# A change to a kernel

A Trainium2 kernel in raw Bass. Each change is traced through the code before it is run; then its result is given, and at the end why.

## The inputs

The reference program's inputs, by name, type and shape:

~~~text
x: float32 [2, 1024, 512]
ctx_1024: float32 [2, 2048, 512]
g_xattn: float32 [1]
g_ffn: float32 [1]
L0_xattn_cos: float32 [2048, 32]
L0_xattn_sin: float32 [2048, 32]
L0_xattn_ln_lat_g: float32 [512]
L0_xattn_ln_lat_b: float32 [512]
L0_xattn_ln_ctx_g: float32 [512]
L0_xattn_ln_ctx_b: float32 [512]
L0_xattn_Wq: float32 [512, 1024]
L0_xattn_Wkv: float32 [512, 2048]
L0_xattn_Wo: float32 [1024, 512]
L0_xattn_bo: float32 [512]
L0_ffn_rhs: float32 [512, 512]
~~~

## The kernel

This version passes the check below. Parts that the changes do not touch are left out, as marked.

~~~python
from contextlib import ExitStack
import concourse.bass as bass
from concourse import mybir
F32 = mybir.dt.float32
F32R = mybir.dt.float32r
BF16 = mybir.dt.bfloat16
ALU = mybir.AluOpType
ACT = mybir.ActivationFunctionType
AX = mybir.AxisListType
P = 128
BATCH = 2
NQ = 1024
NS = 2048
DIM = 512
HEADS = 16
DHEAD = 64
HALF = DHEAD // 2
INNER = HEADS * DHEAD
KT = DIM // P
CH = 512
CT = CH // P
QCH = BATCH * NQ // CH
CCH = BATCH * NS // CH
QUADS = HEADS // 4
PAIRS = HEADS // 2
ALLPAIRS = BATCH * PAIRS
STEPS = NS // P
OT = INNER // P
EPS = 1e-5
SCALE = DHEAD**-0.5
# ... lines 31 to 34 left out
def flamingo_kernel(
    nc: bass.Bass,
    x: bass.AP,
    context: bass.AP,
    g_xattn: bass.AP,
    g_ffn: bass.AP,
    cos_t: bass.AP,
    sin_t: bass.AP,
    affines: bass.AP,
    wq: bass.AP,
    wkv: bass.AP,
    wo: bass.AP,
    bo: bass.AP,
    rhs_t: bass.AP,
    out: bass.AP,
):
    q_scr = nc.dram_tensor("q_scr", (BATCH, INNER, 2, NQ), F32, kind="Internal").ap()
    k_scr = nc.dram_tensor("k_scr", (BATCH, QUADS, 4, P, NS), F32, kind="Internal").ap()
    v_scr = nc.dram_tensor("v_scr", (BATCH * NS, INNER), F32, kind="Internal").ap()
    sum_scr = nc.dram_tensor("sum_scr", (ALLPAIRS, 2, NQ), F32, kind="Internal").ap()
    rec_scr = nc.dram_tensor("rec_scr", (ALLPAIRS, 2, NQ), F32, kind="Internal").ap()
    o_scr = nc.dram_tensor("o_scr", (BATCH, INNER, NQ), F32, kind="Internal").ap()
    with ExitStack() as ctx:
        sb, _, sem = tools(nc, ctx)
        ident = sb("ident", [P, P])
        ident_bf = sb("ident_bf", [P, P], BF16)
        ones = sb("ones", [P, P])
        eps_col = sb("eps_col", [P, 1])
        gates = sb("gates", [P, 2])
        gate_tanh = sb("gate_tanh", [P, 2])
        with ExitStack() as early:
            esb, _, _ = tools(nc, early)
            w_stage = esb("w_stage", [P, 2, 2048])
# ... lines 68 to 85 stand in the diff
        with ExitStack() as stage:
            projections(nc, stage, x, context, cos_t, sin_t, affines, wq, wkv, q_scr, k_scr, v_scr,
                        ident, ident_bf, ones, eps_col, g_xattn, g_ffn, gates, gate_tanh, w_stage, raw, tok, load_pair,
                        v_stored)
        with ExitStack() as scratch:
            ssb, _, _ = tools(nc, scratch)
            rhs_raw = ssb("rhs_raw", [P, KT, DIM])
# ... lines 93 to 99 stand in the diff
                      rhs_raw, rhs_int, diag, bo_row, o_scr, ident, ident_bf, ones)
# ... lines 101 to 107 stand in the diff
        self.wo_lo = sb("wo_lo", [P, OT, DIM], F32R)
# ... lines 109 to 116 stand in the diff
        self.rec_sq = sb("rec_sq", [P, 2, NQ // P])
        self.o_loaded = [sem(f"o_loaded{i}") for i in range(2)]
        self.o_hi_made = sem("o_hi_made3")
        self.sum_copied = sem("sum_copied")
        self.sum_stored = sem("sum_stored")
        self.sum_in = sem("sum_in")
        self.rec_made = sem("rec_made")
        self.rec_stored = sem("rec_stored")
        self.rec_in = sem("rec_in")
        self.o_copied = sem("o_copied")
        self.o_made = sem("o_made")
        self.o_stored = sem("o_stored")
class PairEnds:
    def __init__(self, late, sum_scr, rec_scr, o_scr):
        self.late, self.sum_scr, self.rec_scr, self.o_scr = late, sum_scr, rec_scr, o_scr
    def store_sums(self, sp, n):
        late = self.late
        sp.wait_ge(late.sum_copied, n + 1)
        sp.dma_start(self.sum_scr[n], late.sum_row[0:P:DHEAD, :]).then_inc(late.sum_stored, 16)
    def load_sums(self, sp, n):
        late = self.late
# ... lines 138 to 141 left out
        late = self.late
# ... lines 143 to 145 left out
    def load_reciprocals(self, sp, n):
        late = self.late
        sp.wait_ge(late.rec_stored, 16 * (n + 1))
        for a in range(2):
            sp.dma_start(late.recip[a * DHEAD:(a + 1) * DHEAD, :],
                         self.rec_scr[n, a:a + 1, :].broadcast_to((DHEAD, NQ))).then_inc(late.rec_in, 16)
# ... lines 152 to 154 left out
    def store_output(self, sp, n, b, pair):
        late = self.late
        sp.wait_ge(late.o_made, 2 * (n + 1))
        sp.dma_start(self.o_scr[b, bass.ds(pair * P, P), :], late.o_out[:, :]).then_inc(late.o_stored, 16)
    def reciprocals(self, dve, n):
        late = self.late
        dve.wait_ge(late.sum_in, 16 * (n + 1))
        if not isinstance(n, int) or n >= 1:
            dve.wait_ge(late.rec_stored, 16 * n)
        dve.reciprocal(late.rec_sq[:, :, :], late.sum_sq[:, :, :]).then_inc(late.rec_made, 1)
    def normalise(self, eng, n, half):
        late = self.late
        cols = slice(half * NQ // 2, (half + 1) * NQ // 2)
        if half == 0:
            eng.wait_ge(late.rec_in, 32 * (n + 1))
            eng.wait_ge(late.o_copied, n + 1)
            if not isinstance(n, int) or n >= 1:
                eng.wait_ge(late.o_stored, 16 * n)
        eng.tensor_tensor(late.o_out[:, cols], late.o_raw[:, cols], late.recip[:, cols], ALU.mult
                          ).then_inc(late.o_made, 1)
def tools(nc, ctx):
    def sb(name, shape, dt=F32):
        return ctx.enter_context(nc.sbuf_tensor(name, shape, dt))
    def ps(name, shape, dt=F32):
        return ctx.enter_context(nc.psum_tensor(name, shape, dt))
    def sem(name):
        return ctx.enter_context(nc.semaphore(name))
    return sb, ps, sem
def split_product(pe, acc, stationary, moving, waits=((), (), ())):
    terms = [(s, m) for a, b in ((0, 0), (1, 0), (0, 1))
             for s, m in zip(stationary[a], moving[b], strict=True)]
    for n, (s, m) in enumerate(terms):
# ... lines 187 to 189 left out
        last = pe.matmul(acc, s, m, start=(n == 0), stop=(n == len(terms) - 1))
    return last
def projections(nc, ctx, x, context, cos_t, sin_t, affines, wq, wkv, q_scr, k_scr, v_scr,
                ident, ident_bf, ones, eps_col, g_xattn, g_ffn, gates, gate_tanh, w_stage, raw, tok, load_pair,
                v_stored):
    sb, ps, sem = tools(nc, ctx)
    WST = 2
    gains = sb("gains", [P, 4, KT])
    moments = sb("moments", [P, CT, 6])
# ... lines 199 to 201 left out
    meanvar = sb("meanvar", [P, CT, 2])
    std = sb("std", [P, CT])
    rstd = sb("rstd", [P, CT])
# ... lines 205 to 215 left out
    v_out = sb("v_out", [P, CT, INNER])
# ... lines 217 to 224 left out
    proj_ps = ps("proj_ps", [P, 4, CH])
    turn_ps = ps("turn_ps", [P, KT, CH])
    consts_set = sem("consts_set")
    ident_set = sem("ident_set")
    gains_in = sem("gains_in")
    gates_in = sem("gates_in")
    raw_in = [sem(f"raw_in{i}") for i in range(2)]
    rope_in = [sem(f"rope_in{i}") for i in range(2)]
    stage_in = [sem(f"stage_in{i}") for i in range(WST)]
# ... lines 234 to 240 stand in the diff
    rstd_made = sem("rstd_made")
    normed = sem("normed")
    front_moments_made = sem("front_moments_made")
    front_meanvar_made = sem("front_meanvar_made")
# ... lines 245 to 254 stand in the diff
    tok_lo_made = sem("tok_lo_made")
    q_summed = sem("q_summed")
    q_hi_made = sem("q_hi_made")
    q_lo_made = sem("q_lo_made")
    q_stored = [sem(f"q_stored{i}") for i in range(QSLOT)]
    v_summed = sem("v_summed")
# ... lines 261 to 266 left out
    k_lo_made = sem("k_lo_made")
    k_stored = [sem(f"k_stored{i}") for i in range(2)]
    MT = INNER // P
    IN_TURN = [(what, j) for j in range(QUADS) for what in "kv"]
    K_AHEAD = IN_TURN[:5] + [("k", 3), ("v", 2), ("v", 3)]
    def banks(what, j, order):
# ... lines 273 to 278 stand in the diff
        if isinstance(n, int) and n < QCH + 2:
            eng.wait_ge(q_summed, MT * (n - 1))
        else:
            eng.wait_ge(k_summed, QUADS * (n - QCH - 1))
    block = ctx.enter_context(nc.Block())
    @block.sync
    def _(sp):
        def load_chunk(n, slot, src):
            if not isinstance(n, int) or n >= 2:
                sp.wait_ge(turned, KT * (n - 1))
            sp.dma_start(raw[:, slot, :, :], src.rearrange("(t p) d -> p t d", p=P)).then_inc(raw_in[slot], 16)
        def load_rope(c, slot, s0):
            if not isinstance(c, int) or c >= 2:
                sp.wait_ge(k_rotated, 2 * QUADS * (c - 1))
            for f, table in enumerate((cos_t, sin_t)):
                for j in range(4):
                    sp.dma_start(rope[j * HALF:(j + 1) * HALF, slot, f, :],
                                 table[:, bass.ds(s0, CH)]).then_inc(rope_in[slot], 16)
        def load_stage(w):
# ... lines 298 to 309 left out
            else:
                row = (w - 2) * P
                for k in range(2):
                    sp.dma_start(w_stage[:, s, k * INNER:(k + 1) * INNER],
                                 wkv[row:row + P, k * INNER:(k + 1) * INNER]).then_inc(stage_in[s], 16)
        def store_q(n, m):
            g = MT * n + m
            s = g % QSLOT
            b, c0 = n * CH // NQ, n * CH % NQ
            for part, made, t in ((0, q_hi_made, q_hi), (1, q_lo_made, q_lo)):
                sp.wait_ge(made, g + 1)
                sp.dma_start(q_scr[b, m * P:(m + 1) * P, part, c0:c0 + CH],
# ... lines 322 to 331 stand in the diff
        load_chunk(1, 1, chunk_rows(1))
        load_stage(2)
        load_stage(3)
        for n in range(QCH):
            for m in range(MT):
                store_q(n, m)
# ... lines 338 to 343 left out
        def store_v(c, t, tok0):
            sp.wait_ge(v_copied, CT * c + t + 1)
            sp.dma_start(v_scr[bass.ds(tok0 + t * P, P), :], v_out[:, t, :]).then_inc(v_stored[t], 16)
        def store_k(c, quad, b, s0, part):
            s = quad % 2
            made, t = ((k_hi_made, k_hi), (k_lo_made, k_lo))[part]
            sp.wait_ge(made, QUADS * c + quad + 1)
            for half in range(2):
                sp.dma_start(k_scr[b, quad, 2 * part + half, :, bass.ds(s0, CH)],
                             t[:, s, half, :].bitcast(F32)).then_inc(k_stored[s], 16)
        def context_chunk(c, slot, ahead, order=IN_TURN):
            b, s0, tok0 = sp.snap(c // 4), sp.snap((c % 4) * CH), sp.snap(c * CH)
            for what, j in order:
# ... lines 357 to 365 left out
                if j == 2 and ahead:
                    load_chunk(c + QCH + 2, slot, context[bass.ds(tok0 + 2 * CH, CH), :])
# ... lines 368 to 375 left out
        for s in range(CT):
# ... lines 377 to 379 left out
        sp.wait_ge(turned, KT * (QCH + CCH))
# ... lines 381 to 388 left out
    def _(pool):
        pool.memset(ident[:, :], 0.0).then_inc(consts_set, 1)
# ... lines 391 to 395 left out
        for m in (ident, ident_bf):
# ... lines 397 to 406 left out
    def _(act):
        def split_weight(w):
            s = w % WST
            act.wait_ge(stage_in[s], 32 * (w // WST + 1))
            dst = wq_hi[:, w, :, :] if w < 2 else wkv_hi[:, w - 2, :]
            act.activation(dst, w_stage[:, s, :], ACT.Copy).then_inc(w_hi_made, 1)
# ... lines 413 to 419 stand in the diff
            which = 0 if isinstance(n, int) and n < QCH else 2
            if not isinstance(n, int) or n >= 1:
                act.wait_ge(tok_lo_made, n)
            for k in range(KT):
                act.wait_ge(turned, KT * n + k + 1)
                act.activation(tok[:, k, :], turn_ps[:, k, :], ACT.Identity, bias=gains[:, which + 1, k:k + 1],
                               scale=gains[:, which, k:k + 1]).then_inc(affine_made, 1)
        act.dma_start(gates[:, 0:1], g_xattn.broadcast_to((P, 1))).then_inc(gates_in, 16)
# ... lines 428 to 435 stand in the diff
        split_weight(1)
        for n in range(QCH):
            for m in range(MT):
                g = MT * n + m
                act.wait_ge(q_summed, g + 1)
                if g >= QSLOT:
                    act.wait_ge(q_stored[g % QSLOT], 32 * (g // QSLOT))
                act.activation(q_hi[:, g % QSLOT, :], proj_ps[:, g % 4, :], ACT.Copy).then_inc(q_hi_made, 1)
                if (n, m) == (0, 0):
                    sqrt(1)
                if m == 6 and n + 2 <= QCH:
                    sqrt(n + 2)
# ... lines 448 to 451 left out
        def context_chunk(c, slot, ahead, order=IN_TURN):
            if ahead:
                sqrt(c + QCH + 1)
            for what, j in order:
                if what == "k":
                    if isinstance(c, int) and c == 0 and j == 0:
# ... lines 458 to 461 left out
                    if not (isinstance(c, int) and c == 0 and j < 2):
# ... lines 463 to 465 left out
                act.wait_ge(v_summed, CT * c + j + 1)
                if not (isinstance(c, int) and c == 0):
# ... lines 468 to 474 left out
                context_chunk(2 * i + 2 - slot, slot, True)
        act.wait_ge(gates_in, 32)
        act.activation(gate_tanh[:, :], gates[:, :], ACT.Tanh)
        act.activation(warm[:, 1:2], eps_col[:, :], ACT.Exp)
        context_chunk(CCH - 1, 1, False, K_AHEAD)
    @block.vector
# ... lines 481 to 494 stand in the diff
            last.then_inc(meanvar_made, 1)
        def chunk_turn(n):
# ... lines 497 to 505 stand in the diff
            last.then_inc(normed, 1)
        def tok_split(n, slot):
            slot_read(dve, n)
            for half in range(2):
                rows = slice(half * KT // 2, (half + 1) * KT // 2)
                dve.wait_ge(affine_made, KT * n + rows.stop)
                last = dve.tensor_copy(tok_hi[:, slot, rows, :], tok[:, rows, :])
            last.then_inc(tok_hi_made, 1)
            dve.wait_ge(tok_hi_made, n + 1)
            dve.tensor_tensor(tok_lo[:, slot, :, :], tok[:, :, :], tok_hi[:, slot, :, :].bitcast(F32),
                              ALU.subtract).then_inc(tok_lo_made, 1)
        def wq_rest(w):
# ... lines 518 to 527 stand in the diff
        measure(1, 1)
        for n in range(QCH):
            slot = (n + 1) % 2
            for m in range(MT):
                g = MT * n + m
                dve.wait_ge(q_hi_made, g + 1)
                dve.tensor_tensor(q_lo[:, g % QSLOT, :], proj_ps[:, g % 4, :],
                                  q_hi[:, g % QSLOT, :].bitcast(F32), ALU.subtract).then_inc(q_lo_made, 1)
                if (n, m) == (0, 0):
                    normalise(1, 1)
                if m == 5 and n + 2 <= QCH:
                    measure(n + 2, n % 2)
                if m == 6 and n + 2 <= QCH:
                    normalise(n + 2, n % 2)
                if m == (4 if n == 0 else 3):
                    tok_split(n + 1, slot)
        def context_chunk(c, slot, ahead):
# ... lines 545 to 547 left out
            for j in range(QUADS):
# ... lines 549 to 551 left out
                for f, made in ((0, k_cos), (1, k_sin)):
                    last = dve.tensor_tensor(made[:, :, :], k_raw[:, s, :, :],
                                             rope[:, slot, f:f + 1, :].broadcast_to((P, 2, CH)), ALU.mult)
                last.then_inc(k_turning, 1)
                dve.wait_ge(k_turning, g + 1)
                if not (isinstance(c, int) and c == 0 and j < 2):
# ... lines 558 to 561 left out
                if not (isinstance(c, int) and c == 0 and j < 2):
# ... lines 563 to 567 left out
                if j == 0 and ahead:
                    normalise(c + QCH + 1, 1 - slot)
                if j == 1 and ahead:
                    tok_split(c + QCH + 1, 1 - slot)
        context_chunk(0, 0, True)
        with dve.Fori(0, CCH // 2 - 1) as i:
            for slot in (1, 0):
                context_chunk(2 * i + 2 - slot, slot, True)
        context_chunk(CCH - 1, 1, False)
# ... lines 577 to 598 stand in the diff
                g = MT * n + m
                if g >= 4:
                    pe.wait_ge(q_lo_made, g - 3)
                w, c0 = m // (MT // 2), m % (MT // 2) * P
                last = split_product(
                    pe, proj_ps[:, g % 4, :],
# ... lines 605 to 607 left out
                last.then_inc(q_summed, 1)
                if m == (4 if n == 0 else 3):
                    turn(n + 1, 1 - slot)
        pe.wait_ge(w_hi_made, 6)
        pe.wait_ge(wkv_lo_made, 4)
        def context_chunk(c, slot, ahead, order=IN_TURN):
            for what, j in order:
                if what == "k":
                    if order is K_AHEAD and j == 3:
                        pe.wait_ge(affine_made, KT * (QCH + CCH))
                    elif not (isinstance(c, int) and c == 0 and j == 0):
                        pe.wait_ge(k_copied, QUADS * c + j)
                    for half in range(2):
                        if isinstance(c, int) and c == 0 and j == 0:
                            pe.wait_ge(q_lo_made, QCH * MT - 1 + half)
                        cols = (2 * j + half) * P
                        last = split_product(
                            pe, banks(what, j, order)[:, half, :],
                            [[w[:, k, cols:cols + P] for k in range(KT)] for w in (wkv_hi, wkv_lo)],
                            [[t[:, slot, k, :] for k in range(KT)] for t in (tok_hi, tok_lo)],
                            [[(tok_hi_made, c + QCH + 1)], [], [(tok_lo_made, c + QCH + 1)]])
                    last.then_inc(k_summed, 1)
                    continue
                if not (isinstance(c, int) and c == 0 and j == 0) and not (order is K_AHEAD and j == 3):
                    pe.wait_ge(v_copied, CT * c + j)
                for half in range(2):
                    cols = INNER + half * CH
                    last = split_product(
                        pe, banks(what, j, order)[:, half, :],
                        [[t[:, slot, k, j * P:(j + 1) * P] for k in range(KT)] for t in (tok_hi, tok_lo)],
                        [[w[:, k, cols:cols + CH] for k in range(KT)] for w in (wkv_hi, wkv_lo)])
                last.then_inc(v_summed, 1)
                if j == 1 and ahead:
                    turn(c + QCH + 1, 1 - slot)
        context_chunk(0, 0, True)
        with pe.Fori(0, CCH // 2 - 1) as i:
            for slot in (1, 0):
                context_chunk(2 * i + 2 - slot, slot, True)
        context_chunk(CCH - 1, 1, False, K_AHEAD)
def attention(nc, ctx, load_pair, k_st, q_st, v_st, kqv_in, v_stored, late, ends, gate_tanh, wo, bo, rhs_t,
              rhs_raw, rhs_int, diag, bo_row, o_scr, ident, ident_bf, ones):
# ... lines 649 to 655 stand in the diff
    wo_raw = sb("wo_raw", [P, 2, DIM])
# ... lines 657 to 663 stand in the diff
    row_ps = sum_ps[:, 0:DIM]
    scored = sem("scored")
    exped = sem("exped")
    clipped = sem("clipped")
    added = sem("added")
    valued = sem("valued")
    summed = sem("summed")
    bo_in = sem("bo_in")
    wo_in = sem("wo_in")
    wo_hi_made = sem("wo_hi_made")
    wo_lo_made = sem("wo_lo_made")
    rhs_in = sem("rhs_in")
    rhs_step = sem("rhs_step")
    diag_made = sem("diag_made")
    rhs_turned = sem("rhs_turned")
# ... lines 679 to 685 stand in the diff
        return isinstance(n, int) and n < k
    def all_pairs(eng, body):
        body(0, 0)
        body(1, 1)
        with eng.Fori(1, ALLPAIRS // 2 - 1) as i:
            for slot in range(2):
                body(2 * i + slot, slot)
# ... lines 693 to 696 left out
    def _(sp):
        def load(n, slot, b, pair):
            quad, j = sp.snap(pair // 2), sp.snap((pair % 2) * 2)
            if not first(n, 2):
                sp.wait_ge(valued, STEPS * (n - 1))
            load_pair(sp, slot, b, quad, j, pair)
        for s in range(CT):
# ... lines 704 to 724 left out
        for t in range(2):
            sp.dma_start(late.o_in[:, t, :, :],
                         o_scr[0, :, t * P:(t + 1) * P].rearrange("(k p) n -> p k n", p=P)).then_inc(late.o_loaded[t], 16)
        ends.fetch_reciprocals(sp, ALLPAIRS - 2)
        ends.store_output(sp, ALLPAIRS - 2, BATCH - 1, PAIRS - 2)
    @block.tensor
    def _(pe):
# ... lines 732 to 746 stand in the diff
            pe.wait_ge(clipped, g + 1)
            if s == 0 and not first(n):
                pe.wait_ge(late.o_copied, n)
            for half in range(2):
                cols = slice(half * 512, (half + 1) * 512)
                for a in range(2):
                    rows = slice(a * DHEAD, (a + 1) * DHEAD)
                    last = pe.matmul(value_ps[rows, cols], v_st[slot][:, s, rows], prob[:, s % PSLOT, a, cols],
                                     start=(s == 0), stop=(s == STEPS - 1))
            last.then_inc(valued, 1)
        def sums(n, slot):
            pe.wait_ge(added, (STEPS - 1) * (n + 1))
# ... lines 759 to 761 left out
            for half in range(2):
                cols = slice(half * 512, (half + 1) * 512)
                for a in range(2):
                    last = pe.matmul(sum_ps[a * DHEAD:(a + 1) * DHEAD, cols], ones[:, 0:DHEAD],
                                     prob_sum[:, slot, a, cols], start=True, stop=True)
            last.then_inc(summed, 1)
        def pair(n, slot):
            scores(n, slot, 0)
            if not first(n):
                values(n - 1, 1 - slot, STEPS - 1)
            for s in range(1, STEPS):
# ... lines 773 to 776 left out
                if isinstance(n, int) and n == 1 and s == 9:
                    pe.wait_ge(rhs_step, KT + 2 + 3 * KT)
                    pe.wait_ge(late.sum_copied, 1)
                    for k in range(KT):
                        for t in range(KT):
                            last = pe.transpose(rhs_ps[:, k, t, :], rhs_int[:, t, k * P:(k + 1) * P], ident_bf[:, :])
                    last.then_inc(rhs_turned, 1)
                if isinstance(n, int) and n == 1 and s == 12:
                    pe.wait_ge(diag_made, KT)
                    pe.wait_ge(rhs_copied, 1)
                    for t in range(KT):
                        last = pe.matmul(row_ps[:, t * P:(t + 1) * P], ones[:, :], diag[:, t, :], start=True, stop=True)
                    last.then_inc(row_made, 1)
        all_pairs(pe, pair)
        values(ALLPAIRS - 1, 1, STEPS - 1)
        sums(ALLPAIRS - 1, 1)
# ... lines 793 to 806 stand in the diff
                act.wait_ge(late.o_made, 2 * n)
            act.activation(late.o_raw[:, :], value_ps[:, :], ACT.Copy).then_inc(late.o_copied, 1)
        def copy_sums(n):
            act.wait_ge(summed, n + 1)
            if not first(n):
                act.wait_ge(late.sum_stored, 16 * n)
            act.activation(late.sum_row[:, :], sum_ps[:, :], ACT.Copy).then_inc(late.sum_copied, 1)
        def pair(n, slot):
# ... lines 815 to 817 left out
            for s in range(1, STEPS):
# ... lines 819 to 821 left out
                if isinstance(n, int) and n == 0 and s in WO_STEPS:
# ... lines 823 to 825 left out
                if isinstance(n, int) and n == 0 and s == 14:
                    act.wait_ge(rhs_step, KT + 1)
                    for t in range(KT):
                        act.activation(diag[:, t, :], ident[:, :], ACT.Copy, scale=rhs_scale[:, t:t + 1]).then_inc(diag_made, 1)
                if isinstance(n, int) and n == 1 and s == 11:
                    act.wait_ge(rhs_turned, 1)
                    act.activation(late.rhs_qt[:, :, :], rhs_ps, ACT.Copy).then_inc(rhs_copied, 1)
                if isinstance(n, int) and n == 1 and s == 14:
                    act.wait_ge(row_made, 1)
                    act.activation(late.scale_row[:, :], row_ps, ACT.Copy).then_inc(row_copied, 1)
        all_pairs(act, pair)
# ... lines 837 to 841 left out
    def _(dve):
        def quantise_rhs(k):
# ... lines 844 to 855 left out
            if k in range(12, 12 + 3 * KT):
                op, t = divmod(k - 12, KT)
                row = rhs_raw[:, t, :]
                dve.wait_ge(rhs_step, KT + 2 if op == 0 else KT + 3 + (op - 1) * KT + t)
                if op == 0:
                    made = dve.tensor_scalar(row, row, rhs_inv[:, t:t + 1], ROUND, ALU.mult, ALU.add)
                elif op == 1:
                    made = dve.tensor_scalar(row, row, ROUND + INT8_MAX, ROUND - INT8_MAX, ALU.min, ALU.max)
                else:
                    made = dve.tensor_scalar(rhs_int[:, t, :], row, ROUND, None, ALU.subtract)
                made.then_inc(rhs_step, 1)
        def add_probs(n, slot, s):
            dve.wait_ge(clipped, STEPS * n + s + 1)
            total = prob_sum[:, slot, :, :]
            if s == 1:
                if not first(n, 2):
                    dve.wait_ge(summed, n - 1)
                dve.tensor_tensor(total, prob[:, 0, :, :], prob[:, 1, :, :], ALU.add).then_inc(added, 1)
            else:
                dve.wait_ge(added, (STEPS - 1) * n + s - 1)
                dve.tensor_tensor(total, total, prob[:, s % PSLOT, :, :], ALU.add).then_inc(added, 1)
        def pair(n, slot):
            for s in range(STEPS):
                tile = prob[:, s % PSLOT, :, :]
                dve.wait_ge(exped, 2 * (STEPS * n + s) + 2)
                dve.tensor_scalar(tile, tile, CLIP_LOW, CLIP_HIGH, ALU.max, ALU.min).then_inc(clipped, 1)
                behind = 0 if isinstance(n, int) and n == ALLPAIRS - 1 else 1
                if s == 0 and not first(n):
                    add_probs(n - 1, 1 - slot, STEPS - 1)
# ... lines 885 to 888 left out
                if s in (10, 13) and not first(n):
                    ends.normalise(dve, n - 1, s // 13)
                if first(n, 2):
                    quantise_rhs(STEPS * n + s)
        all_pairs(dve, pair)
    @block.gpsimd
    def _(pool):
        pool.wait_ge(bo_in, 16)
        pool.tensor_scalar(late.bo_gated[:, :], bo_row[:, :], gate_tanh[:, 0:1], None, ALU.mult)
        for w in range(WO_PIECES):
            rows = slice(2 * w, 2 * w + 2)
            pool.wait_ge(wo_hi_made, w + 1)
            pool.tensor_tensor(late.wo_lo[:, rows, :], wo_raw[:, :, :], late.wo_hi[:, rows, :].bitcast(F32),
                               ALU.subtract).then_inc(wo_lo_made, 1)
def output(nc, ctx, x, o_scr, out, late, ends, gate_tanh, ident_bf, eps_col):
    sb, ps, sem = tools(nc, ctx)
    TILES = BATCH * NQ // P
    TPB = NQ // P
# ... lines 907 to 931 left out
    wo_ps = ps("wo_ps", [P, 2, DIM])
    turn_ps = ps("turn3_ps", [P, 2, 2 * KT, P], BF16)
    ffn_ps = ps("ffn_ps", [P, 2, DIM])
# ... lines 935 to 941 left out
    meanvar_made = sem("meanvar_made3")
    std_made = sem("std_made3")
# ... lines 944 to 950 left out
    def first(t, k=1):
        return isinstance(t, int) and t < k
    def is_last(t):
        return isinstance(t, int) and t == TILES - 1
    def there(t):
        return not isinstance(t, int) or 0 <= t < TILES
    def all_turns(eng, turn):
        for t in range(PEELED):
            turn(t, [(t - k) % 2 for k in range(DEPTH + 1)])
        with eng.Fori(PEELED // 2, TILES // 2) as i:
            for j in range(2):
                turn(2 * i + j, [(j - k) % 2 for k in range(DEPTH + 1)])
        for t in range(TILES, TILES + DEPTH):
            turn(t, [(t - k) % 2 for k in range(DEPTH + 1)])
    def mid_slot(eng, t):
        return t % 4 if isinstance(t, int) else eng.snap(t % 4)
    block = ctx.enter_context(nc.Block())
    @block.sync
    def _(sp):
        def load_x(t, s, row):
            if not first(t, 2):
                sp.wait_ge(biased, t - 1)
            sp.dma_start(x_in[:, s, :], x[bass.ds(row, P), :]).then_inc(x_loaded[s], 16)
        def turn(t, slots):
            b, col, row = sp.snap(t // TPB), sp.snap((t % TPB) * P), sp.snap((t - 1) * P)
            s = slots[0]
            if there(t) and not first(t, 2):
                sp.wait_ge(o_lo_made, t - 1)
                sp.dma_start(late.o_in[:, s, :, :],
                             o_scr[b, :, bass.ds(col, P)].rearrange("(k p) n -> p k n", p=P)
                             ).then_inc(late.o_loaded[s], 16)
            if there(t - 1):
                load_x(t - 1, slots[1], row)
            if isinstance(t, int) and t in (1, 2, 4, 5):
                {1: ends.store_sums, 2: ends.load_sums, 4: ends.store_reciprocals,
                 5: ends.load_reciprocals}[t](sp, LAST)
            if isinstance(t, int) and t == TPB - 1:
                ends.store_output(sp, LAST, BATCH - 1, PAIRS - 1)
                sp.wait_ge(late.o_stored, 16 * ALLPAIRS)
        all_turns(sp, turn)
# ... lines 991 to 993 left out
    def _(pe):
        def turn(t, slots):
            terms = []
            if there(t - 1):
                s = slots[1]
                pe.wait_ge(late.o_hi_made, t)
                if not first(t - 1, 2):
                    pe.wait_ge(mid_made, t - 2)
                terms = [(o[:, s, k, :], w[:, k, :]) for o, w in
                         ((late.o_hi, late.wo_hi), (late.o_hi, late.wo_lo), (o_lo, late.wo_hi)) for k in range(OT)]
            def attend(part):
                for n in part:
                    last = pe.matmul(wo_ps[:, slots[1], :], *terms[n], start=(n == 0), stop=(n == 3 * OT - 1))
                return last
            if terms:
                attend(range(0, 2 * OT))
            if there(t - 3):
                s = slots[3]
                pe.wait_ge(int_made, t - 2)
                if not first(t - 3, 2):
                    pe.wait_ge(qt_copied, t - 4)
                for k in range(KT):
                    last = pe.transpose(turn_ps[:, s, k, :], y_int[:, s, k * P:(k + 1) * P], ident_bf[:, :])
                last.then_inc(int_turned, 1)
            if terms:
                pe.wait_ge(o_lo_made, t)
                attend(range(2 * OT, 3 * OT)).then_inc(attended, 1)
            if there(t - 3):
                pe.wait_ge(qt_copied, t - 2)
                if not first(t - 3, 2):
                    pe.wait_ge(z_made, t - 4)
                for k in range(KT):
                    last = pe.matmul(ffn_ps[:, s, :], y_qt[:, s, k, :], late.rhs_qt[:, k, :],
                                     start=(k == 0), stop=(k == KT - 1))
                last.then_inc(multiplied, 1)
        all_turns(pe, turn)
    @block.scalar
    def _(act):
        def turn(t, slots):
            if there(t) and not first(t):
                s = slots[0]
                act.wait_ge(late.o_loaded[s], 16 * (t // 2 + 1))
                if not first(t, 2):
                    act.wait_ge(attended, t - 1)
                act.activation(late.o_hi[:, s, :, :], late.o_in[:, s, :, :], ACT.Copy).then_inc(late.o_hi_made, 1)
            if there(t - 2):
                s = slots[2]
                act.wait_ge(meanvar_made, t - 1)
                act.activation(std[:, s, :], meanvar[:, s, 1:2], ACT.Sqrt, bias=eps_col[:, 0:1]).then_inc(std_made, 1)
            if there(t - 3):
                s = slots[3]
                act.wait_ge(int_turned, t - 2)
                if not first(t - 3, 2):
                    act.wait_ge(multiplied, t - 4)
                act.activation(y_qt[:, s, :, :], turn_ps[:, s, 0:KT, :], ACT.Copy).then_inc(qt_copied, 1)
            if there(t - 5):
                s = slots[5]
                row = act.snap((t - 5) * P)
                act.wait_ge(res_made, t - 4)
                act.dma_start(out[bass.ds(row, P), :], last_res[:, :] if is_last(t - 5) else res[:, s, :]
                              ).then_inc(res_stored[s], 16)
        act.activation(warm[:, :], eps_col[:, :], ACT.Sqrt)
        all_turns(act, turn)
    @block.vector
    def _(dve):
        def measure(t, slots):
# ... lines 1060 to 1071 left out
            dve.bn_aggr(meanvar[:, s, :], moments[:, :]).then_inc(meanvar_made, 1)
# ... lines 1073 to 1079 left out
        def quantise(t, slots):
            s, s4 = slots[2], mid_slot(dve, t - 2)
            base = CHAIN * (t - 2)
            dve.wait_ge(std_made, t - 1)
# ... lines 1084 to 1103 left out
        def turn(t, slots):
            if there(t - 2):
                measure(t, slots)
            if isinstance(t, int) and t == 3:
                ends.reciprocals(dve, LAST)
            ending = isinstance(t, int) and t == TILES + 1
            if there(t - 4) and not ending:
                finish(t, slots)
            if there(t - 2):
                quantise(t, slots)
            if ending:
                finish(t, slots)
        all_turns(dve, turn)
    @block.gpsimd
    def _(pool):
        def turn(t, slots):
            if there(t):
                s = slots[0]
                pool.wait_ge(late.o_hi_made, t + 1)
                pool.tensor_tensor(o_lo[:, s, :, :], late.o_in[:, s, :, :], late.o_hi[:, s, :, :].bitcast(F32),
                                   ALU.subtract).then_inc(o_lo_made, 1)
            if there(t - 1):
                s = slots[1]
                pool.wait_ge(x_loaded[s], 16 * ((t - 1) // 2 + 1))
                if not first(t - 1, 2):
                    pool.wait_ge(mid_made, t - 2)
                pool.tensor_tensor(x_bias[:, s, :], x_in[:, s, :], late.bo_gated[:, :], ALU.add).then_inc(biased, 1)
            if there(t - 4):
                s, s4 = slots[4], mid_slot(pool, t - 4)
                pool.wait_ge(z_made, t - 3)
                if not first(t - 4, 2) and not is_last(t - 4):
                    pool.wait_ge(res_stored[s], 16 * ((t - 4) // 2))
                pool.tensor_tensor(last_res[:, :] if is_last(t - 4) else res[:, s, :], z[:, s, :], x_mid[:, s4, :],
                                   ALU.add).then_inc(res_made, 1)
            if isinstance(t, int) and t == 5:
                for half in range(2):
                    ends.normalise(pool, LAST, half)
        all_turns(pool, turn)
def kernel(x, ctx_1024, g_xattn, g_ffn, L0_xattn_cos, L0_xattn_sin, L0_xattn_ln_lat_g, L0_xattn_ln_lat_b,
# ... lines 1143 to 1148 left out
    wk = wkv[:, :INNER].reshape(DIM, QUADS, 4, 2, HALF).transpose(0, 1, 3, 2, 4).reshape(DIM, INNER)
    affines = np.stack([np.asarray(v).reshape(KT, P) for v in (
        L0_xattn_ln_lat_g, L0_xattn_ln_lat_b, L0_xattn_ln_ctx_g, L0_xattn_ln_ctx_b)]).transpose(2, 0, 1)
    arrays = {
        "x_dram": np.asarray(x).reshape(BATCH * NQ, DIM),
# ... lines 1154 to 1169 left out
    result = nc.dram_tensor("out_dram", (BATCH * NQ, DIM), F32, kind="ExternalOutput").ap()
    flamingo_kernel(nc, *args, result)
    ran = run_bass_kernel_spmd(nc, [arrays], core_ids=[0])
    return ran.results[0]["out_dram"].reshape(BATCH, NQ, DIM)
~~~

## The check

Each version is built for the chip and then run in the instruction-level simulator with its race detector on. The run must end, and the outputs must be finite and agree with the reference within bounds. A version can fail by a data race, a semaphore race, a deadlock, NaN or inf, wrong values, a read of memory that it has not written, or a refusal by the build. The simulator fills memory that was never written with NaN and refuses most reads of bytes that still belong to an earlier tile. The race detector takes semaphore waits and drains, with what follows from them, as order. Queue order serves between TensorE's matmuls and transposes, except in the row-tile case below; on another engine it does not order a compute instruction's write after an earlier compute instruction's read, whatever the distance. It also counts as data races, when nothing orders them, two engines on one PSUM bank and 32-partition quadrant, reads included; two matmuls from different row tiles of one tiling mode into one bank and quadrant; and two Pool instructions in which different Q7 cores both read or both write the same 16 partitions, the cores being counted from each operand's start partition. A wait on an engine's compute instruction covers its earlier compute instructions. Most reads of SBUF or PSUM bytes last written under another tensor's name are refused, padding included.

## Change 1, to the kernel above

~~~diff
--- before.py
+++ after.py
@@ -68,18 +68,22 @@
             raw = esb("raw", [P, 2, CT, DIM])
             tok = esb("tok", [P, KT, CH])
         k_st = [sb("k_st0", [P, 2, NS], F32R)]
-        q_st = [sb("q_st0", [P, 2, 2, NQ], F32R)]
+        q_st = [sb("q_st0", [P, 2, NQ], F32R)]
         v_st = [sb("v_st0", [P, STEPS, P])]
+        o_raw = sb("o_raw", [P, NQ])
+        o_out = sb("o_out", [P, NQ])
         kqv_in = [sem(f"kqv_in{i}") for i in range(2)]
         v_stored = [sem(f"v_stored{i}") for i in range(CT)]
         def load_pair(sp, slot, b, quad, j, pair):
             for a in range(2):
-                for part in range(4):
-                    sp.dma_start(k_st[slot][part * HALF:(part + 1) * HALF, a, :].bitcast(F32),
-                                 k_scr[b, quad, part, bass.ds((j + a) * HALF, HALF), :]).then_inc(kqv_in[slot], 16)
-                for twice in range(2):
-                    sp.dma_start(q_st[slot][twice * DHEAD:(twice + 1) * DHEAD, a, :, :].bitcast(F32),
-                                 q_scr[b, bass.ds(pair * P + a * DHEAD, DHEAD), :, :]).then_inc(kqv_in[slot], 16)
+                for part in range(2):
+                    for half in range(2):
+                        row = a * DHEAD + half * HALF
+                        sp.dma_start(k_st[slot][row:row + HALF, part, :].bitcast(F32),
+                                     k_scr[b, quad, 2 * part + half, bass.ds((j + a) * HALF, HALF), :]
+                                     ).then_inc(kqv_in[slot], 16)
+            sp.dma_start(q_st[slot][:, :, :].bitcast(F32),
+                         q_scr[b, bass.ds(pair * P, P), :, :]).then_inc(kqv_in[slot], 16)
             sp.dma_start(v_st[slot][:, :, :],
                          v_scr[bass.ds(b * NS, NS), bass.ds(pair * P, P)].rearrange("(t p) d -> p t d", p=P)
                          ).then_inc(kqv_in[slot], 16)
@@ -93,7 +97,7 @@
             rhs_int = ssb("rhs_int", [P, KT, DIM], BF16)
             diag = ssb("diag", [P, KT, P])
             bo_row = ssb("bo_row", [P, DIM])
-        late = Late(sb, sem)
+        late = Late(sb, sem, o_raw, o_out)
         ends = PairEnds(late, sum_scr, rec_scr, o_scr)
         with ExitStack() as stage:
             attention(nc, stage, load_pair, k_st, q_st, v_st, kqv_in, v_stored, late, ends, gate_tanh, wo, bo, rhs_t,
@@ -101,7 +105,7 @@
         with ExitStack() as stage:
             output(nc, stage, x, o_scr, out, late, ends, gate_tanh, ident_bf, eps_col)
 class Late:
-    def __init__(self, sb, sem):
+    def __init__(self, sb, sem, o_raw, o_out):
         self.o_in = sb("o_in", [P, 2, OT, P])
         self.o_hi = sb("o_hi", [P, 2, OT, P], F32R)
         self.wo_hi = sb("wo_hi", [P, OT, DIM], F32R)
@@ -109,8 +113,8 @@
         self.rhs_qt = sb("rhs_qt", [P, KT, DIM], BF16)
         self.scale_row = sb("scale_row", [P, DIM])
         self.bo_gated = sb("bo_gated", [P, DIM])
-        self.o_raw = sb("o_raw", [P, NQ])
-        self.o_out = sb("o_out", [P, NQ])
+        self.o_raw = o_raw
+        self.o_out = o_out
         self.recip = sb("recip", [P, NQ])
         self.sum_row = sb("sum_row", [P, NQ])
         self.sum_sq = sb("sum_sq", [P, 2, NQ // P])
@@ -234,7 +238,7 @@
     w_hi_made = sem("w_hi_made")
     w_lo_made = sem("w_lo_made")
     wkv_lo_made = sem("wkv_lo_made")
-    front_in = sem("front_in")
+    front_in = [sem(f"front_in{i}") for i in range(CT)]
     moments_made = sem("moments_made")
     meanvar_made = sem("meanvar_made")
     std_made = sem("std_made")
@@ -245,10 +249,11 @@
     front_std_made = sem("front_std_made")
     front_rstd_made = sem("front_rstd_made")
     front_normed = sem("front_normed")
-    FRONT_TILES = 1
     CHUNK = (slice(0, CT), moments_made, meanvar_made, std_made, rstd_made, normed)
-    FRONT = (slice(0, FRONT_TILES), front_moments_made, front_meanvar_made, front_std_made, front_rstd_made, front_normed)
-    BACK = (slice(FRONT_TILES, CT),) + CHUNK[1:]
+    SINGLE = [(slice(t, t + 1), front_moments_made, front_meanvar_made, front_std_made, front_rstd_made, front_normed)
+              for t in range(CT)]
+    WARM_EARLY = 56
+    WARM_LATE = 10
     turned = sem("turned")
     affine_made = sem("affine_made")
     tok_hi_made = sem("tok_hi_made")
@@ -273,6 +278,8 @@
         first_bank = 2 if what == "k" else 0
         acc = turn_ps if order is K_AHEAD and j == 3 else proj_ps
         return acc[:, first_bank:first_bank + 2, :]
+    def turns_before(n, part):
+        return part[0].start if part is not CHUNK else n - 1
     def slot_read(eng, n):
         if isinstance(n, int) and n < 2:
             return
@@ -322,10 +329,8 @@
                              t[:, s, :].bitcast(F32)).then_inc(q_stored[s], 16)
         def chunk_rows(n):
             return x[n * CH:(n + 1) * CH, :] if n < QCH else context[(n - QCH) * CH:(n - QCH + 1) * CH, :]
-        for tiles, arrived in ((FRONT[0], front_in), (BACK[0], raw_in[0])):
-            sp.dma_start(raw[:, 0, tiles, :],
-                         x[tiles.start * P:tiles.stop * P, :].rearrange("(t p) d -> p t d", p=P)
-                         ).then_inc(arrived, 16)
+        for t in range(CT):
+            sp.dma_start(raw[:, 0, t, :], x[t * P:(t + 1) * P, :]).then_inc(front_in[t], 16)
         sp.dma_start(gains[:, :, :], affines).then_inc(gains_in, 16)
         load_stage(0)
         load_stage(1)
@@ -413,7 +418,7 @@
         def sqrt(n, part=CHUNK):
             tiles, _, meanvar_made, std_made, _, _ = part
             twice = isinstance(n, int) and n < QCH
-            act.wait_ge(meanvar_made, n + 1)
+            act.wait_ge(meanvar_made, turns_before(n, part) + 1)
             act.activation(std[:, tiles], meanvar[:, tiles, 1], ACT.Sqrt, bias=(eps_sq if twice else eps_col)[:, 0:1],
                            scale=1.0 + EPS if twice else 1.0).then_inc(std_made, 1)
         def affine(n):
@@ -428,8 +433,8 @@
         act.dma_start(gates[:, 1:2], g_ffn.broadcast_to((P, 1))).then_inc(gates_in, 16)
         act.wait_ge(consts_set, 5)
         act.activation(warm[:, 0:1], eps_col[:, :], ACT.Sqrt)
-        sqrt(0, FRONT)
-        sqrt(0, BACK)
+        for part in SINGLE:
+            sqrt(0, part)
         split_weight(0)
         act.wait_ge(gains_in, 16)
         affine(0)
@@ -481,14 +486,14 @@
     def _(dve):
         def measure(n, slot, part=CHUNK):
             tiles, moments_made, meanvar_made, _, _, _ = part
-            if part is FRONT:
-                dve.wait_ge(front_in, 16)
+            if part is CHUNK:
+                dve.wait_ge(raw_in[slot], 16 * chunk_turn(n))
             else:
-                dve.wait_ge(raw_in[slot], 16 * chunk_turn(n))
+                dve.wait_ge(front_in[tiles.start], 16)
             for t in range(CT)[tiles]:
                 last = dve.bn_stats(moments[:, t, :], raw[:, slot, t, :])
             last.then_inc(moments_made, 1)
-            dve.wait_ge(moments_made, n + 1)
+            dve.wait_ge(moments_made, turns_before(n, part) + 1)
             dve.memset(spacer[:, :], 0.0)
             for t in range(CT)[tiles]:
                 last = dve.bn_aggr(meanvar[:, t, :], moments[:, t, :])
@@ -497,9 +502,9 @@
             return n // 2 + 1
         def normalise(n, slot, part=CHUNK):
             tiles, _, _, std_made, rstd_made, normed = part
-            dve.wait_ge(std_made, n + 1)
+            dve.wait_ge(std_made, turns_before(n, part) + 1)
             dve.reciprocal(rstd[:, tiles], std[:, tiles]).then_inc(rstd_made, 1)
-            dve.wait_ge(rstd_made, n + 1)
+            dve.wait_ge(rstd_made, turns_before(n, part) + 1)
             for t in range(CT)[tiles]:
                 last = dve.tensor_scalar(raw[:, slot, t, :], raw[:, slot, t, :], meanvar[:, t, 0:1],
                                          rstd[:, t:t + 1], ALU.subtract, ALU.mult)
@@ -518,10 +523,11 @@
             dve.wait_ge(w_hi_made, w + 1)
             dve.tensor_tensor(wq_lo[:, w, :, :], w_stage[:, w, :].rearrange("p (t c) -> p t c", c=WQ_COLS),
                               wq_hi[:, w, :, :].bitcast(F32), ALU.subtract).then_inc(w_lo_made, 1)
-        for part in (FRONT, BACK):
+        for i, part in enumerate(SINGLE):
             measure(0, 0, part)
-        for part in (FRONT, BACK):
-            normalise(0, 0, part)
+            if i:
+                normalise(0, 0, SINGLE[i - 1])
+        normalise(0, 0, SINGLE[-1])
         wq_rest(0)
         tok_split(0, 0)
         wq_rest(1)
@@ -577,22 +583,27 @@
     @block.tensor
     def _(pe):
         def turn(n, slot):
-            parted = isinstance(n, int) and n == 0
-            if parted:
-                pe.wait_ge(front_normed, 1)
-                for k in range(KT):
-                    for t in range(FRONT_TILES):
-                        pe.transpose(turn_ps[:, k, t * P:(t + 1) * P], raw[:, slot, t, k * P:(k + 1) * P], ident[:, :])
-            pe.wait_ge(normed, n + 1)
+            pe.wait_ge(normed, n)
             for k in range(KT):
-                if not isinstance(n, int) or n >= 1:
-                    pe.wait_ge(affine_made, KT * (n - 1) + k + 1)
-                for t in range(FRONT_TILES if parted else 0, CT):
+                pe.wait_ge(affine_made, KT * (n - 1) + k + 1)
+                for t in range(CT):
                     last = pe.transpose(turn_ps[:, k, t * P:(t + 1) * P], raw[:, slot, t, k * P:(k + 1) * P],
                                         ident[:, :])
                 last.then_inc(turned, 1)
+        def keep_busy(times):
+            for i in range(times):
+                pe.transpose(proj_ps[:, 3, 0:P], ident[:, :], ident[:, :])
+        def turn_singles():
+            for t in range(CT):
+                pe.wait_ge(front_normed, t + 1)
+                for k in range(KT):
+                    last = pe.transpose(turn_ps[:, k, t * P:(t + 1) * P], raw[:, 0, t, k * P:(k + 1) * P], ident[:, :])
+                    if t == CT - 1:
+                        last.then_inc(turned, 1)
         pe.wait_ge(ident_set, 2)
-        turn(0, 0)
+        keep_busy(WARM_EARLY)
+        turn_singles()
+        keep_busy(WARM_LATE)
         for n in range(QCH):
             slot = n % 2
             for m in range(MT):
@@ -649,7 +660,7 @@
     sb, ps, sem = tools(nc, ctx)
     PSLOT = 4
     k_st.append(sb("k_st1", [P, 2, NS], F32R))
-    q_st.append(sb("q_st1", [P, 2, 2, NQ], F32R))
+    q_st.append(sb("q_st1", [P, 2, NQ], F32R))
     v_st.append(sb("v_st1", [P, STEPS, P]))
     prob = sb("prob", [P, PSLOT, 2, NQ])
     prob_sum = sb("prob_sum", [P, 2, 2, NQ])
@@ -657,7 +668,7 @@
     rhs_amax = sb("rhs_amax", [P, KT])
     rhs_scale = sb("rhs_scale", [P, KT])
     rhs_inv = sb("rhs_inv", [P, KT])
-    score_ps = ps("score_ps", [P, 2, NQ])
+    score_ps = ps("score_ps", [P, 2, 2, NQ // 2])
     value_ps = ps("value_ps", [P, NQ])
     sum_ps = ps("sum_ps", [P, NQ])
     rhs_ps = sum_ps[:, :].bitcast(BF16).rearrange("p (k t c) -> p k t c", k=KT, t=KT)
@@ -679,7 +690,8 @@
     rhs_copied = sem("rhs_copied")
     row_made = sem("row_made")
     row_copied = sem("row_copied")
-    KQV = 16 * 13
+    KQV = 16 * 10
+    TERMS = ((0, 0), (1, 0), (0, 1))
     WO_PIECES = OT // 2
     WO_STEPS = (3, 9, 11, 13)
     def first(n, k=1):
@@ -732,15 +744,16 @@
         def scores(n, slot, s):
             if s == 0:
                 pe.wait_ge(kqv_in[slot], KQV * (n // 2 + 1))
-            for a in range(2):
-                g = 2 * (STEPS * n + s) + a
+            for half in range(2):
+                g = 2 * (STEPS * n + s) + half
                 if not (first(n) and s == 0):
                     pe.wait_ge(exped, g - 1)
-                for half in range(2):
-                    cols = slice(half * 512, (half + 1) * 512)
-                    for part in range(2):
-                        last = pe.matmul(score_ps[:, a, cols], k_st[slot][:, a, s * P:(s + 1) * P],
-                                         q_st[slot][:, a, part, cols], start=(part == 0), stop=(part == 1))
+                cols = slice(half * 512, (half + 1) * 512)
+                for t, (k_part, q_part) in enumerate(TERMS):
+                    for a in range(2):
+                        rows = slice(a * DHEAD, (a + 1) * DHEAD)
+                        last = pe.matmul(score_ps[:, half, a, :], k_st[slot][rows, k_part, s * P:(s + 1) * P],
+                                         q_st[slot][rows, q_part, cols], start=(t == 0), stop=(t == len(TERMS) - 1))
                 last.then_inc(scored, 1)
         def values(n, slot, s):
             g = STEPS * n + s
@@ -793,14 +806,15 @@
     @block.scalar
     def _(act):
         def exps(n, s):
-            for a in range(2):
+            for half in range(2):
                 g = STEPS * n + s
-                act.wait_ge(scored, 2 * g + a + 1)
+                cols = slice(half * 512, (half + 1) * 512)
+                act.wait_ge(scored, 2 * g + half + 1)
                 if not (first(n) and s < PSLOT):
                     act.wait_ge(valued, g - PSLOT + 1)
                     behind = max(s - PSLOT, 1) if s >= PSLOT else s - PSLOT + 1
                     act.wait_ge(added, (STEPS - 1) * n + behind)
-                act.activation(prob[:, s % PSLOT, a, :], score_ps[:, a, :], ACT.Exp, scale=SCALE).then_inc(exped, 1)
+                act.activation(prob[:, s % PSLOT, :, cols], score_ps[:, half, :, :], ACT.Exp, scale=SCALE).then_inc(exped, 1)
         def copy_values(n):
             act.wait_ge(valued, STEPS * (n + 1))
             if not first(n):
~~~

### Trace

Step 1. Hunks in order.
- Setup: `q_st0` shrinks from [P,2,2,NQ] (16 KiB) to [P,2,NQ] (8 KiB). `o_raw` and `o_out` (4 KiB each) move here. `load_pair` splits heads onto partitions 0-63 and 64-127.
- `Late`: receives `o_raw` and `o_out` instead of allocating them.
- Semaphores: `front_in` becomes four. `FRONT`/`BACK` become `SINGLE`, one part per 128-row tile. `turns_before` is added.
- sync: four DMAs load chunk 0, each on `front_in[t]`.
- scalar: `sqrt` counts through `turns_before`, and `SINGLE` is looped.
- vector: `measure` and `normalise` count through `turns_before`; the first chunk is handled tile by tile.
- tensor: `turn` loses its n = 0 branch; `turn_singles` and `keep_busy` are added.
- attention: `q_st1` shrinks, `score_ps` becomes [P,2,2,512], `KQV` is 160, `scores` uses 64-row tiles, and `exps` works by half.

Step 2. Placement. `early` closes before `k_st`, so `k_st0`, `q_st0`, `v_st0` appear to reuse the 40 KiB of `w_stage` (16), `raw` (16) and `tok` (8). The new sequence is 16 + 8 + 8 + 4 + 4 = 40 KiB, the same total. `q_st0` now falls on `raw` slot 0, `v_st0` on `raw` slot 1, and `o_raw`/`o_out` on `tok`. Is `raw` finished before the first pair is loaded? `sp.wait_ge(turned, KT * (QCH + CCH))` is 48, all twelve chunks turned. The load itself is in left-out lines after that wait. `o_raw` is first written in the attention stage by `act.activation(late.o_raw[:, :], value_ps[:, :], ACT.Copy)`, under its own name, and `o_out` by `normalise` before `store_output`. `o_in` and `o_hi` remain the first 16 KiB of `Late`, so the scratch tensors keep their overlay.

Step 3. `load_pair` counts and contents. K needs 2 heads x 2 parts x 2 halves = 8 DMAs, plus one Q and one V: 10, matching `KQV = 16 * 10`. For a = 1, half = 1, row = 96, and 96:128 takes `k_scr[b, quad, 2*part+1, (j+1)*32...]`. Formerly index `part` of 0..3 gave hi-half0, hi-half1, lo-half0, lo-half1; `2 * part + half` agrees. Q rows `pair * P` + a*64 + d line up with K rows.

Step 4. Scores. Could the two row tiles meet in one bank? `score_ps[:, half, a, :]` is 512 fp32 = 2 KiB, one bank each: a = 0 writes banks 0 and 2 of that tensor, a = 1 writes 1 and 3. The Trainium skill's PSUM page warns that different row tiles in one bank and quadrant collide, but each bank here belongs to one row tile for every s. Reuse: for n = 0, s = 1, half 0, g = 2 waits `exped` 1, the exp of half 0 at s = 0; half 1 waits 2. `exps` waits `scored` 2g+half+1, on the last matmul for both heads. `clipped` follows `exped` 2g+2, so both halves are there. The three `TERMS` drop only lo x lo. Nothing fails here.

Step 5. Counters of the first chunk. SINGLE t waits `front_in[t]` at 16, then `front_moments_made`, `front_std_made` and `front_rstd_made` at t+1; each part raises them once, in order t = 0..3. On DVE the order is measure 0, measure 1, normalise 0, ..., measure 3, normalise 2, normalise 3; ACT's `sqrt` needs only measure t, so no cycle appears. In-place normalising follows `bn_stats` through the moments wait. `turn_singles` waits `front_normed` t+1 and raises `turned` four times at t = 3, giving KT. For CHUNK n = 1, `moments_made`, `std_made` and `normed` stand at 1 and the waits are n = 1. These moved together because chunk 0 no longer raises the CHUNK semaphores.

Step 6. Did `raw_in` move with them? Formerly the BACK DMA of chunk 0 did `.then_inc(raw_in[0], 16)`. The new DMAs raise only `front_in[t]`. The wait is `dve.wait_ge(raw_in[slot], 16 * chunk_turn(n))`, and `chunk_turn` is still `return n // 2 + 1`, its whole body by the line numbering.
- n = 1, slot 1: the wait is 16; `load_chunk(1, 1, ...)` gives 16. It passes.
- n = 2, slot 0, from `measure(n + 2, n % 2)` at chunk loop n = 0, m = 5: the wait is 32. `load_chunk(2, 0, ...)` gives 16, the first increment `raw_in[0]` ever receives.
Can a later load supply the rest? The next slot 0 load is chunk 4, and `load_chunk` first does `sp.wait_ge(turned, KT * (n - 1))` = 12, three chunks turned. `turned` reaches 12 only after `turn(2, ...)`, which waits `normed` 2, raised by `normalise(2, 0)` behind the stuck `measure(2, 0)` on the same queue.
The load calls for chunks 2 to 5 are in left-out lines, unaltered by the diff. In the earlier version 16 from BACK plus 16 from chunk 2 made exactly 32, so one increment per load is what the printed wait fits.

Step 7. Spread of the stall. DVE stops at m = 5 of the first chunk after `q_lo` for g = 5. ACT reaches `sqrt(2)` at m == 6 and waits `meanvar_made` 2, which never comes. PE continues until `pe.wait_ge(q_lo_made, g - 3)` at g = 10 needs 7, but only 6 exist. SP waits in `store_q` for `q_lo_made`. All four queues rest on DVE, on every schedule.

Step 8. `keep_busy` writes `proj_ps[:, 3, 0:P]` from `ident` after `ident_set` 2; its reader comes only after the g = 3 matmul with `start` on the same engine, which queue order serves. No earlier race shows in the front part.

Step 9. Weighing. The attention rewrite traces clean. The lost 16 on `raw_in[0]` is certain and met within the first query chunk, before attention starts. The forecast is a hang with DVE waiting for `raw_in[0]` at 32 while it holds 16.

Verdict before the run: it deadlocks (chance of passing: 3 in 100).

### Result

The version deadlocked.

~~~text
DeadlockException: Deadlock detected!
simulate(): machine quiescent with 22 timeline(s) still parked — deadlock:
  core 0 I-1145: parked on SemWait { wait: SyncWait { sync_type: semaphore, id: 110, ant_name: Some("raw_in0"), wait_mode: sem_ge_imm, wait_value: Some(32), wait_reg: None }, receive_overhead_ns: 7 }
  core 0 I-1935: parked on SemWait { wait: SyncWait { sync_type: semaphore, id: 139, ant_name: Some("q_lo_made"), wait_mode: sem_ge_imm, wait_value: Some(7), wait_reg: None }, receive_overhead_ns: 12 }
  core 0 I-688: parked on SemWait { wait: SyncWait { sync_type: semaphore, id: 116, ant_name: Some("w_hi_made"), wait_mode: sem_ge_imm, wait_value: Some(4), wait_reg: None }, receive_overhead_ns: 35 }
[cut]
~~~

## Trying a fix

Step 6 found it: `raw_in0` parked at 32 is chunk 2's wait in `measure`; `q_lo_made` 7 is step 7's tensor wait. The `w_hi_made` 4 owner is unprinted, and the list is cut. The repair must count only `load_chunk` increments; the wait itself is edited because `chunk_turn` may have left-out users.

~~~diff
--- before.py
+++ after.py
@@ -488,5 +488,5 @@
             tiles, moments_made, meanvar_made, _, _, _ = part
             if part is CHUNK:
-                dve.wait_ge(raw_in[slot], 16 * chunk_turn(n))
+                dve.wait_ge(raw_in[slot], 16 * ((n + 1) // 2))
             else:
                 dve.wait_ge(front_in[tiles.start], 16)
~~~

Chunks 1 and 2 now wait for 16, chunks 3 and 4 for 32, exactly one increment per load in each slot. The next load of a slot waits for `turned` of the chunk before it in that slot, so its increment follows the wait. The risk is a left-out wait on `raw_in`, or a second fault in the rewritten attention stage, which the failing run never reached. The printed scores, banks and space totals agree, so a pass is likely. Chance of passing: 88 in 100.

The patched version passed the check.

The passing run bears out the count; the patched version was not run on a chip. The patch cures the fault and gives up nothing of the change. Mending the return line of `chunk_turn` instead would be safe only if no left-out line needs its old value; no printed line calls it now, and whether a left-out one does is not shown. The try's count for chunks 2 and up rests on load and `measure` calls that are left out in part; the pass agrees with it. "`q_lo_made` 7 is step 7's tensor wait" is not settled: `store_q` waits for 7 at g = 6 too, and I-1935's engine is unprinted.

## Why change 1 failed

The deciding rule comes from the code: a `wait_ge` whose count nobody can supply never ends. Before the change the `BACK` transfer of chunk 0 gave slot 0 the increment that the `+ 1` in `chunk_turn` counts, so both slots fitted one formula. A chip would hang too (not run); the Trainium skill's page on debugging hangs lists unsatisfiable semaphore waits as a usual cause.

The trace in hindsight. The forecast was right. Step 6 decided it by pairing the removed increment with the unchanged `chunk_turn`, and its arithmetic holds. Step 2 leaned on left-out lines for the first load of a pair, and step 6 for the calls of later chunk loads. Step 7's claim that SP waits in `store_q` is not settled: `load_stage` comes before it, its body is left out, and I-688's engine is unprinted. The passing run of the patched version shows that the placement, the 64-row score tiles and the `KQV` count hold in the simulator.

To carry over. When a change moves a transfer's completion to a new semaphore, recount every wait on the old one, in each slot, including waits with a helper the diff leaves untouched.
